# Access to the packed constants (transpose identity, causal mask, per-head scale columns) in the retention plus FFN kernel

A Trainium2 kernel in raw Bass for eight cores, reviewed for correctness before it was run.

## The reference

~~~python
import numpy as np
import jax
import jax.numpy as jnp
def _softmax(x, axis=-1):
    return jax.nn.softmax(x, axis=axis)
def _gelu(x):
    return jax.nn.gelu(x, approximate=True)
def _silu(x):
    return jax.nn.silu(x)
def _sigmoid(x):
    return jax.nn.sigmoid(x)
def _layernorm(x, axis=-1, eps=1e-5):
    m = jnp.mean(x, axis=axis, keepdims=True)
    v = jnp.var(x, axis=axis, keepdims=True)
    return (x - m) / jnp.sqrt(v + eps)
def _scatter_add(tgt, idx, src, axis=0):
    return tgt.at[idx].add(src)
def _segment_sum(src, seg, n):
    return jax.ops.segment_sum(src, seg, n)
kernel_name = 'mk_recurrent_d1_jaxref_1024_1e9bef'
def setup_inputs(seed: int = 0):
    np.random.seed(seed)
    _w = jnp.asarray
    def _L0_attn_setup():
        import jax, jax.numpy as jnp
        import numpy as np
        D_MODEL = 1024
        NUM_HEADS = 4
        KEY_DIM = 1024
        VALUE_DIM = 2048
        HEAD_QK = KEY_DIM // NUM_HEADS
        HEAD_V = VALUE_DIM // NUM_HEADS
        EPS = 1e-05
        CHUNK = 64
        ROPE_BASE = 10000.0
        def apply_rotary(q, k):
            n, d = (q.shape[1], q.shape[-1])
            inv_freq = 1.0 / ROPE_BASE ** (jnp.arange(0, d, 2, dtype=jnp.float32) / d)
            t = jnp.arange(n, dtype=jnp.float32)
            freqs = jnp.outer(t, inv_freq)
            cos = jnp.cos(freqs)[None, :, None, :]
            sin = jnp.sin(freqs)[None, :, None, :]
            def rot(x):
                x1, x2 = jnp.split(x, 2, axis=-1)
                return jnp.concatenate([x1 * cos - x2 * sin, x2 * cos + x1 * sin], axis=-1)
            return (rot(q), rot(k))
        def chunk_retention(q, k, v, gamma, chunk=CHUNK):
            B, H, N, dk = q.shape
            dv = v.shape[-1]
            NC = N // chunk
            qc = jnp.moveaxis(q.reshape(B, H, NC, chunk, dk), 2, 0)
            kc = jnp.moveaxis(k.reshape(B, H, NC, chunk, dk), 2, 0)
            vc = jnp.moveaxis(v.reshape(B, H, NC, chunk, dv), 2, 0)
            idx = jnp.arange(chunk)
            rel = idx[:, None] - idx[None, :]
            D = jnp.where(rel >= 0, gamma[:, None, None] ** rel, 0.0)
            cross_q = (gamma[:, None] ** (idx + 1))[None, :, :, None]
            cross_k = (gamma[:, None] ** (chunk - 1 - idx))[None, :, :, None]
            gC = (gamma ** chunk)[None, :, None, None]
            def step(S, qkv):
                qb, kb, vb = qkv
                attn = jnp.einsum('bhid,bhjd->bhij', qb, kb) * D[None]
                o_intra = jnp.einsum('bhij,bhjd->bhid', attn, vb)
                o_inter = jnp.einsum('bhid,bhde->bhie', qb * cross_q, S)
                S_new = gC * S + jnp.einsum('bhjd,bhje->bhde', kb * cross_k, vb)
                return (S_new, o_intra + o_inter)
            S0 = jnp.zeros((B, H, dk, dv), dtype=q.dtype)
            _, o = jax.lax.scan(step, S0, (qc, kc, vc))
            return jnp.moveaxis(o, 0, 2).reshape(B, H, N, dv)
        def rmsnorm(x, w):
            var = jnp.mean(x * x, axis=-1, keepdims=True)
            return x * jax.lax.rsqrt(var + EPS) * w
        key = jax.random.key(seed)
        ks = jax.random.split(key, 7)
        B, N = (2, 4096)
        s = 0.02
        return {'x': jax.random.normal(ks[0], (B, N, D_MODEL), dtype=jnp.float32), 'Wq': jax.random.normal(ks[1], (D_MODEL, D_MODEL), dtype=jnp.float32) * s, 'Wk': jax.random.normal(ks[2], (D_MODEL, D_MODEL), dtype=jnp.float32) * s, 'Wv': jax.random.normal(ks[3], (D_MODEL, VALUE_DIM), dtype=jnp.float32) * s, 'Wg': jax.random.normal(ks[4], (D_MODEL, VALUE_DIM), dtype=jnp.float32) * s, 'Wo': jax.random.normal(ks[5], (VALUE_DIM, D_MODEL), dtype=jnp.float32) * s, 'gn_weight': jnp.ones((HEAD_V,), dtype=jnp.float32)}
    _L0_attn_in = _L0_attn_setup()
    def _L0_ffn_setup():
        import jax, jax.numpy as jnp
        import numpy as np
        DIM = 1024
        HIDDEN = 3072
        SCALE = 1.0 / 127.0
        def _dequant(w_int, dtype):
            return w_int.astype(dtype) * jnp.asarray(SCALE, dtype)
        key = jax.random.key(seed)
        k_x, k_g, k_u, k_d = jax.random.split(key, 4)
        x = jax.random.normal(k_x, (4, 2048, DIM), dtype=jnp.float32)
        w_gate = jax.random.randint(k_g, (HIDDEN, DIM), -127, 128, dtype=jnp.int32)
        w_up = jax.random.randint(k_u, (HIDDEN, DIM), -127, 128, dtype=jnp.int32)
        w_down = jax.random.randint(k_d, (DIM, HIDDEN), -127, 128, dtype=jnp.int32)
        return {'x': x, 'w_gate': w_gate, 'w_up': w_up, 'w_down': w_down}
    _L0_ffn_in = _L0_ffn_setup()
    _d = {
        "L0_attn_x": _L0_attn_in["x"],
        "L0_attn_Wq": _L0_attn_in["Wq"],
        "L0_attn_Wk": _L0_attn_in["Wk"],
        "L0_attn_Wv": _L0_attn_in["Wv"],
        "L0_attn_Wg": _L0_attn_in["Wg"],
        "L0_attn_Wo": _L0_attn_in["Wo"],
        "L0_attn_gn_weight": _L0_attn_in["gn_weight"],
        "L0_ffn_w_gate": _L0_ffn_in["w_gate"],
        "L0_ffn_w_up": _L0_ffn_in["w_up"],
        "L0_ffn_w_down": _L0_ffn_in["w_down"],
    }
    _x0 = _d["L0_attn_x"]
    _d["L0_attn_x"] = jax.random.normal(jax.random.fold_in(jax.random.key(seed), 1), (16, 2048, 1024), dtype=_x0.dtype)
    del _x0
    return _d
def reference(L0_attn_x, L0_attn_Wq, L0_attn_Wk, L0_attn_Wv, L0_attn_Wg, L0_attn_Wo, L0_attn_gn_weight, L0_ffn_w_gate, L0_ffn_w_up, L0_ffn_w_down):
    def _L0_attn_ref(x, Wq, Wk, Wv, Wg, Wo, gn_weight):
        import jax, jax.numpy as jnp
        import numpy as np
        D_MODEL = 1024
        NUM_HEADS = 4
        KEY_DIM = 1024
        VALUE_DIM = 2048
        HEAD_QK = KEY_DIM // NUM_HEADS
        HEAD_V = VALUE_DIM // NUM_HEADS
        EPS = 1e-05
        CHUNK = 64
        ROPE_BASE = 10000.0
        def apply_rotary(q, k):
            n, d = (q.shape[1], q.shape[-1])
            inv_freq = 1.0 / ROPE_BASE ** (jnp.arange(0, d, 2, dtype=jnp.float32) / d)
            t = jnp.arange(n, dtype=jnp.float32)
            freqs = jnp.outer(t, inv_freq)
            cos = jnp.cos(freqs)[None, :, None, :]
            sin = jnp.sin(freqs)[None, :, None, :]
            def rot(x):
                x1, x2 = jnp.split(x, 2, axis=-1)
                return jnp.concatenate([x1 * cos - x2 * sin, x2 * cos + x1 * sin], axis=-1)
            return (rot(q), rot(k))
        def chunk_retention(q, k, v, gamma, chunk=CHUNK):
            B, H, N, dk = q.shape
            dv = v.shape[-1]
            NC = N // chunk
            qc = jnp.moveaxis(q.reshape(B, H, NC, chunk, dk), 2, 0)
            kc = jnp.moveaxis(k.reshape(B, H, NC, chunk, dk), 2, 0)
            vc = jnp.moveaxis(v.reshape(B, H, NC, chunk, dv), 2, 0)
            idx = jnp.arange(chunk)
            rel = idx[:, None] - idx[None, :]
            D = jnp.where(rel >= 0, gamma[:, None, None] ** rel, 0.0)
            cross_q = (gamma[:, None] ** (idx + 1))[None, :, :, None]
            cross_k = (gamma[:, None] ** (chunk - 1 - idx))[None, :, :, None]
            gC = (gamma ** chunk)[None, :, None, None]
            def step(S, qkv):
                qb, kb, vb = qkv
                attn = jnp.einsum('bhid,bhjd->bhij', qb, kb) * D[None]
                o_intra = jnp.einsum('bhij,bhjd->bhid', attn, vb)
                o_inter = jnp.einsum('bhid,bhde->bhie', qb * cross_q, S)
                S_new = gC * S + jnp.einsum('bhjd,bhje->bhde', kb * cross_k, vb)
                return (S_new, o_intra + o_inter)
            S0 = jnp.zeros((B, H, dk, dv), dtype=q.dtype)
            _, o = jax.lax.scan(step, S0, (qc, kc, vc))
            return jnp.moveaxis(o, 0, 2).reshape(B, H, N, dv)
        def rmsnorm(x, w):
            var = jnp.mean(x * x, axis=-1, keepdims=True)
            return x * jax.lax.rsqrt(var + EPS) * w
        B, N, _ = x.shape
        H = NUM_HEADS
        q1 = (x @ Wq).reshape(B, N, H, HEAD_QK)
        k1 = (x @ Wk).reshape(B, N, H, HEAD_QK)
        q1, k1 = apply_rotary(q1, k1)
        q = jnp.transpose(q1, (0, 2, 1, 3)) * HEAD_QK ** (-0.5)
        k = jnp.transpose(k1, (0, 2, 1, 3))
        v = jnp.transpose((x @ Wv).reshape(B, N, H, HEAD_V), (0, 2, 1, 3))
        gamma = 1.0 - jnp.exp2(-5.0 - jnp.arange(H, dtype=jnp.float32))
        o = chunk_retention(q, k, v, gamma)
        o = jnp.transpose(o, (0, 2, 1, 3))
        o = rmsnorm(o, gn_weight)
        g = jax.nn.silu(x @ Wg)
        o = o.reshape(B, N, VALUE_DIM) * g
        return o @ Wo
    def _L0_ffn_ref(x, w_gate, w_up, w_down):
        import jax, jax.numpy as jnp
        import numpy as np
        DIM = 1024
        HIDDEN = 3072
        SCALE = 1.0 / 127.0
        def _dequant(w_int, dtype):
            return w_int.astype(dtype) * jnp.asarray(SCALE, dtype)
        wg = _dequant(w_gate, x.dtype)
        wu = _dequant(w_up, x.dtype)
        wd = _dequant(w_down, x.dtype)
        gate = jnp.einsum('bsd,hd->bsh', x, wg)
        up = jnp.einsum('bsd,hd->bsh', x, wu)
        h = jax.nn.silu(gate) * up
        return jnp.einsum('bsh,dh->bsd', h, wd)
    x = L0_attn_x
    xn = _layernorm(x, axis=-1)
    s = _L0_attn_ref(xn, L0_attn_Wq, L0_attn_Wk, L0_attn_Wv, L0_attn_Wg, L0_attn_Wo, L0_attn_gn_weight)
    g = _silu(_L0_ffn_ref(xn, L0_ffn_w_gate, L0_ffn_w_up, L0_ffn_w_down))
    x = x + s * g
    return x
~~~

## The kernel before

This version read memory that it had not written, or went out of bounds:

~~~text
RuntimeError: Attempt to read data for sbuf tensor idm_sb_46 (id: 10) accessed memory that's potentially conflicting with
  - cst_sb_45 (line 100, 
~~~

~~~python
import numpy as np
import ml_dtypes
import concourse.bass as bass
import concourse.mybir as mybir
from concourse.bass_utils import run_bass_kernel_spmd
BF = ml_dtypes.bfloat16
F32 = mybir.dt.float32
BF16 = mybir.dt.bfloat16
I32 = mybir.dt.int32
AF = mybir.ActivationFunctionType
ALU = mybir.AluOpType
NCORE = 8
SEQ = 2
T = 2048
D = 1024
H = 4
DV = 512
KC = D // 128
HID = 3072
HM = HID // 128
NB = 4
NCH = 16
EPS = 1e-5
Q127 = 1.0 / 127.0
SQRT2 = 1.4142135623730951
MAGIC = float(0x5F3759DF)
GAMMAS = [1.0 - 2.0 ** (-5.0 - h) for h in range(H)]
GC = [g ** 128 for g in GAMMAS]
class Sem:
    def __init__(self, nc, name):
        self.h = nc.alloc_semaphore(name)
        self.n = 0
class Lane:
    def __init__(self):
        self.q = []
        self.seen = {}
    def wait(self, *toks):
        for tok in toks:
            if tok is None:
                continue
            sem, v = tok
            if v <= 0 or self.seen.get(sem, 0) >= v:
                continue
            self.seen[sem] = v
            self.q.append((None, sem, v))
    def do(self, fn, sem=None, k=1):
        self.q.append((fn, sem, k))
        if sem is None:
            return None
        sem.n += k
        return (sem, sem.n)
    def replay(self, eng):
        for fn, sem, k in self.q:
            if fn is None:
                eng.wait_ge(sem.h, k)
            else:
                ins = fn(eng)
                if sem is not None:
                    ins.then_inc(sem.h, k)
def _host_consts():
    f = np.arange(128, dtype=np.float64)
    inv_freq = 1.0 / (10000.0 ** (2.0 * f / 256.0))
    ang = np.outer(inv_freq, np.arange(T, dtype=np.float64))
    cosb = np.cos(ang).astype(BF)
    sinb = np.sin(ang).astype(BF)
    j = np.arange(128)
    idm = np.zeros((128, 256), dtype=np.float64)
    idm[:, 0:128] = np.eye(128)
    idm[:, 128:256] = (j[None, :] >= j[:, None])
    sml = np.zeros((128, 8), dtype=np.float64)
    for h in range(H):
        sml[:, h] = GAMMAS[h] ** (127.0 - j)
        c = GAMMAS[h] ** (j + 1.0) / 16.0
        sml[:, 4 + h] = 1024.0 * EPS / (c * c)
    return cosb, sinb, idm.astype(BF), sml.astype(np.float32)
def build_nc():
    nc = bass.Bass("TRN2", target_bir_lowering=False)
    DT = nc.dram_tensor
    x_d = DT("x", [SEQ * T, D], F32, kind="ExternalInput")
    wq_d = DT("wq", [H, 128, 2048], F32, kind="ExternalInput")
    wk_d = DT("wk", [H, 128, 2048], F32, kind="ExternalInput")
    wv_d = DT("wv", [H, 128, 4096], F32, kind="ExternalInput")
    wg_d = DT("wgt", [H, 128, 4096], F32, kind="ExternalInput")
    wo_d = DT("wo", [128, 16 * D], F32, kind="ExternalInput")
    gn_d = DT("gn", [128, 4], F32, kind="ExternalInput")
    fgw_d = DT("fgw", [HM, 128, D], I32, kind="ExternalInput")
    fuw_d = DT("fuw", [HM, 128, D], I32, kind="ExternalInput")
    fdw_d = DT("fdw", [128, HM * D], I32, kind="ExternalInput")
    cos_d = DT("cosb", [128, T], BF16, kind="ExternalInput")
    sin_d = DT("sinb", [128, T], BF16, kind="ExternalInput")
    cst_d = DT("cst", [128, 136], F32, kind="ExternalInput")
    wgu_bf = DT("wgu_bf", [HM, 128, 2048], BF16, kind="Internal")
    og_sp = DT("og_sp", [SEQ * NCH, 128, 2048], BF16, kind="Internal")
    out_d = DT("out", [SEQ * T, D], F32, kind="ExternalOutput")
    base = (nc.sbuf_base + 31) // 32 * 32
    room = (nc.sbuf_usable_end - base) // 32 * 32
    nc.alloc_sbuf_tensor("arena", [128, room // 2], BF16)
    pos = [base]
    def at(name, cols, dt, offset):
        return nc.alloc_sbuf_tensor_at(name, [128, cols], dt, offset=offset)
    def take(nbytes):
        o = pos[0]
        pos[0] += (nbytes + 31) // 32 * 32
        assert pos[0] <= base + room, (pos[0], base + room)
        return o
    def new(name, cols, dt):
        return at(name, cols, dt, take(cols * (4 if dt == F32 else 2)))
    cos_sb = new("cos_sb", T, BF16)
    sin_sb = new("sin_sb", T, BF16)
    o_cst = take(544)
    cst_sb = at("cst_sb", 136, F32, o_cst)
    idm_sb = at("idm_sb", 256, BF16, o_cst)
    sml_sb = at("sml_sb", 8, F32, o_cst + 512)
    gn_sb = new("gn_sb", 4, F32)
    ss_sb = new("ss_sb", 4, F32)
    st_sb = new("st_sb", 2 * 12, F32)
    mv_sb = new("mv_sb", 2 * 2, F32)
    nl_sb = new("nl_sb", 2 * 4, F32)
    nr_sb = new("nr_sb", 4 * 4, F32)
    xnT = new("xnT", KC * T, BF16)
    o_wo = take(32768)
    wo_sb = at("wo_sb", 16 * D, BF16, o_wo)
    xa = at("xa", 8 * D, F32, o_wo)
    r1 = take(24576)
    wgu = at("wgu", 6 * 2048, BF16, r1)
    r2 = take(49152)
    wd_sb = at("wd_sb", HM * D, BF16, r2)
    WB = []
    for nm, o in (("A", r1), ("B", r2), ("C", r2 + 24576)):
        WB.append((at("wq" + nm, 2048, BF16, o), at("wk" + nm, 2048, BF16, o + 4096),
                   at("wv" + nm, 4096, BF16, o + 8192), at("wg" + nm, 4096, BF16, o + 16384)))
    xn0 = at("xn0", 8 * D, BF16, r2 + 24576)
    r3 = take(24576)
    hT = at("hT", HM * 512, BF16, r3)
    BL = []
    for i in range(2):
        o = r3 + 12288 * i
        BL.append((at(f"qT{i}", 1024, BF16, o), at(f"kT{i}", 1024, BF16, o + 2048),
                   at(f"vt{i}", 2048, BF16, o + 4096), at(f"gg{i}", 2048, BF16, o + 8192)))
    z1 = take(8192)
    ogl = at("ogl", 2 * 2048, BF16, z1)
    Sb = [at("S0", 1024, BF16, z1), at("S1", 1024, BF16, z1 + 2048)]
    eraw = at("eraw", 2 * 1024, BF16, z1 + 4096)
    z2 = take(8192)
    ropeA = at("ropeA", 1024, BF16, z2)
    ropeB = at("ropeB", 1024, BF16, z2 + 2048)
    og = at("og", 4 * 512, BF16, z2 + 4096)
    z3 = take(4096)
    ktok = at("ktok", 2 * 1024, BF16, z3)
    ox = [at("ox0", D, F32, z3), at("ox1", D, F32, z2), at("ox2", D, F32, z2 + 4096)]
    z4 = take(4096)
    g2 = at("g2", D, F32, z4)
    atm = at("atm", 2 * 128, BF16, z4)
    dump = at("dump", 512, BF16, z4 + 512)
    st0 = at("st0", 4 * 12, F32, z4 + 1536)
    mv0 = at("mv0", 4 * 2, F32, z4 + 1536 + 256)
    nl0 = at("nl0", 20, F32, z4 + 1536 + 320)
    sg = new("sg", 3 * 512, BF16)
    xl = new("xl", 2 * D, F32)
    xn = new("xn", 2 * D, BF16)
    ring = [nc.alloc_psum_tensor(f"R{i}", [128, 512], F32) for i in range(4)]
    OA = nc.alloc_psum_tensor("OA", [128, 1024], F32)
    U = nc.alloc_psum_tensor("U", [128, 1024], F32)
    S = {n: Sem(nc, n) for n in (
        "pe act dve poolc const gn wo0 w0 w1 w2 w3 w4 w5 w6 w7 w8 w9 w10 w11 "
        "xl0 xl1 xa0 xa1 xa2 xa3 xa4 xa5 xa6 xa7 ox0 ox1 ox2 st0 st1 st2 "
        "ogs0 ogs1 ogs2 ogs3 kt0 kt1 xt0 xt1 xt2 xt3 ogl0 ogl1 cs0 cs1 cs2 cs3 "
        "wgu0 wgu1 wgu2 wgu3 wgu4 wgu5 wdb wdc pc0 pc1 pc2 pc3 "
        "wqA wkA wvA wgA wqB wkB wvB wgB wqC wkC wvC wgC").split()}
    PE, ACT, DVE, POOL, SP = Lane(), Lane(), Lane(), Lane(), Lane()
    sPE, sACT, sDVE, sPC = S["pe"], S["act"], S["dve"], S["poolc"]
    def dma(lane, sem, out, in_):
        return lane.do(lambda e: e.dma_start(out=out, in_=in_), sem, 16)
    def dma_t(sem, out, in_):
        return SP.do(lambda e: e.dma_start_transpose(out=out, in_=in_), sem, 16)
    ring_free = [None] * 4
    ring_i = [0]
    free = {"U": None, ("O", 0): None, ("O", 1): None}
    g2_free = [None]
    w_tok = {}
    w_use = [None] * 3
    xn_tok = {}
    xl_tok, xl_free = [None] * 2, [None] * 2
    xn_free = [None] * 2
    blk_free = [dict(q=None, k=None, v=None, g=None) for _ in range(2)]
    rope_tok, v_tok, g_tok = {}, {}, {}
    rope_last = [None]
    ox_tok, ox_free = [None] * 3, [None] * 3
    kt_tok, kt_free = {}, [None] * 2
    eraw_free = [None] * 2
    t_const = [None]
    gn_tok = [None]
    def consts():
        t_const[0] = dma(SP, S["const"], cst_sb[:, :], cst_d[:, :])
    def gn_load():
        gn_tok[0] = dma(SP, S["gn"], gn_sb[:, :], gn_d[:, :])
    cs_tok = [None] * NB
    def cs_load(n):
        for o_, i_ in ((cos_sb, cos_d), (sin_sb, sin_d)):
            cs_tok[n] = dma(SP, S[f"cs{n}"], o_[:, n * 512:(n + 1) * 512], i_[:, n * 512:(n + 1) * 512])
        return cs_tok[n]
    def rsqrt16(lane, sem, tok, v, y, a, z):
        lane.wait(tok)
        t = lane.do(lambda e: e.tensor_scalar(out=y.bitcast(I32), in0=v.bitcast(I32), scalar1=-0.5,
                                              scalar2=MAGIC, op0=ALU.mult, op1=ALU.add), sem)
        for p, q, c in ((y, z, -3.0), (z, y, -12.0)):
            lane.wait(t)
            t = lane.do(lambda e, p=p: e.tensor_scalar(out=a, in0=p, scalar1=p, scalar2=v,
                                                       op0=ALU.mult, op1=ALU.mult), sem)
            lane.wait(t)
            t = lane.do(lambda e, p=p, q=q, c=c: e.tensor_scalar(out=q, in0=a, scalar1=c, scalar2=p,
                                                                 op0=ALU.add, op1=ALU.mult), sem)
        return t
    def ln_load(s, t):
        b = t % 2
        SP.wait(xl_free[b])
        row = s * T + t * 128
        xl_tok[b] = dma(SP, S[f"xl{b}"], xl[:, b * D:(b + 1) * D], x_d[row:row + 128, :])
    def ln_norm(s, t):
        b = t % 2
        xs = xl[:, b * D:(b + 1) * D]
        DVE.wait(xl_tok[b])
        DVE.do(lambda e: e.bn_stats(out=st_sb[:, b * 12:b * 12 + 6], in_=xs[:, 0:512]))
        t0 = DVE.do(lambda e: e.bn_stats(out=st_sb[:, b * 12 + 6:b * 12 + 12], in_=xs[:, 512:1024]), sDVE)
        DVE.wait(t0)
        t1 = DVE.do(lambda e: e.bn_aggr(out=mv_sb[:, b * 2:b * 2 + 2], in_=st_sb[:, b * 12:b * 12 + 12]), sDVE)
        DVE.wait(t1)
        v_ = nl_sb[:, b * 4:b * 4 + 1]
        t2 = DVE.do(lambda e: e.tensor_scalar(out=v_, in0=mv_sb[:, b * 2 + 1:b * 2 + 2],
                                              scalar1=256.0, scalar2=256.0 * EPS, op0=ALU.mult, op1=ALU.add), sDVE)
        t2 = rsqrt16(DVE, sDVE, t2, v_, nl_sb[:, b * 4 + 1:b * 4 + 2], nl_sb[:, b * 4 + 2:b * 4 + 3],
                     nl_sb[:, b * 4 + 3:b * 4 + 4])
        DVE.wait(t2, xn_free[b])
        t3 = DVE.do(lambda e: e.tensor_scalar(out=xn[:, b * D:(b + 1) * D], in0=xs,
                                              scalar1=mv_sb[:, b * 2:b * 2 + 1],
                                              scalar2=nl_sb[:, b * 4 + 1:b * 4 + 2],
                                              op0=ALU.subtract, op1=ALU.mult), sDVE)
        xl_free[b] = t3
        return t3
    xa_tok, xa_free = [None] * 8, [None] * 8
    xn0_free = [None] * 8
    def xa_load(t):
        q = t % 8
        SP.wait(xa_free[q])
        xa_tok[q] = dma(SP, S[f"xa{q}"], xa[:, q * D:(q + 1) * D], x_d[t * 128:(t + 1) * 128, :])
        return xa_tok[q]
    st_last = [None] * 4
    def ln0_stats(t):
        c = t % 4
        xs = xa[:, (t % 8) * D:(t % 8 + 1) * D]
        DVE.wait(xa_tok[t % 8], st_last[c])
        DVE.do(lambda e: e.bn_stats(out=st0[:, c * 12:c * 12 + 6], in_=xs[:, 0:512]))
        t0 = DVE.do(lambda e: e.bn_stats(out=st0[:, c * 12 + 6:c * 12 + 12], in_=xs[:, 512:1024]), sDVE)
        DVE.wait(t0)
        st_last[c] = DVE.do(lambda e: e.bn_aggr(out=mv0[:, c * 2:c * 2 + 2],
                                                in_=st0[:, c * 12:c * 12 + 12]), sDVE)
    def ln0_chain(t, act):
        c = t % 4
        v, y, z, a, nb = (nl0[:, o + c:o + c + 1] for o in (0, 4, 8, 12, 16))
        DVE.wait(st_last[c])
        tok = DVE.do(lambda e: e.tensor_scalar(out=v, in0=mv0[:, 2 * c + 1:2 * c + 2], scalar1=256.0,
                                               scalar2=256.0 * EPS, op0=ALU.mult, op1=ALU.add), sDVE)
        tok = rsqrt16(DVE, sDVE, tok, v, y, a, z)
        if act:
            DVE.wait(tok)
            tok = DVE.do(lambda e: e.scalar_tensor_tensor(out=nb, in0=mv0[:, 2 * c:2 * c + 1],
                                                          scalar=-1.0, in1=y, op0=ALU.mult, op1=ALU.mult), sDVE)
        return tok
    def ln0_apply(t, t_chain, act):
        c, b = t % 4, t % 8
        xs = xa[:, b * D:(b + 1) * D]
        dst = xn0[:, b * D:(b + 1) * D]
        if not act:
            DVE.wait(t_chain, xn0_free[b])
            tok = DVE.do(lambda e: e.tensor_scalar(out=dst, in0=xs, scalar1=mv0[:, c * 2:c * 2 + 1],
                                                   scalar2=nl0[:, 4 + c:5 + c],
                                                   op0=ALU.subtract, op1=ALU.mult), sDVE)
        else:
            ACT.wait(t_chain, xn0_free[b])
            tok = ACT.do(lambda e: e.activation(out=dst, in_=xs, func=AF.Identity, scale=nl0[:, 4 + c:5 + c],
                                                bias=nl0[:, 16 + c:17 + c]), sACT)
        xa_free[b] = tok
        st_last[c] = tok
        return tok
    def xnT_tile(t):
        return xnT[:, :].rearrange("p (k t) -> p k t", k=KC)[:, :, t * 128:(t + 1) * 128]
    def ln_trans_pe(t, t_norm):
        r = ring_i[0] % 4
        ring_i[0] += 1
        X = ring[r][:, :].bitcast(BF16)
        PE.wait(t_const[0], t_norm, ring_free[r])
        def tr(e):
            for k in range(KC):
                ins = e.transpose(X[:, k * 128:(k + 1) * 128],
                                  xn0[:, t * D + k * 128:t * D + (k + 1) * 128], idm_sb[:, 0:128])
            return ins
        t_pe = PE.do(tr, sPE)
        xn0_free[t % 8] = t_pe
        ACT.wait(t_pe)
        ring_free[r] = ACT.do(lambda e: e.copy(out=xnT_tile(t), in_=X.rearrange("p (k t) -> p k t", k=KC)), sACT)
        xn_tok[(0, t)] = ring_free[r]
    def ln0_trans(t, t_norm):
        b = t % 8
        SP.wait(t_norm)
        xn_tok[(0, t)] = xn0_free[b] = dma_t(S[f"xt{t % 4}"], xnT_tile(t), xn0[:, b * D:(b + 1) * D])
    def ln_trans(s, t, t_norm, t_room):
        b = t % 2
        SP.wait(t_norm, t_room)
        xn_tok[(s, t)] = xn_free[b] = dma_t(S[f"xt{t % 4}"], xnT_tile(t), xn[:, b * D:(b + 1) * D])
    def group(mm, *toks, parts=((0, None),)):
        r = ring_i[0] % 4
        ring_i[0] += 1
        PE.wait(ring_free[r], *toks)
        def go(e, k0, k1):
            for k in range(k0, k1):
                l, m = mm(k)
                ins = e.matmul(ring[r][:, :], l, m, start=(k == 0), stop=(k == KC - 1))
            return ins
        for n, (k0, t_w) in enumerate(parts):
            k1 = parts[n + 1][0] if n + 1 < len(parts) else KC
            PE.wait(t_w)
            tok = PE.do(lambda e, k0=k0, k1=k1: go(e, k0, k1), sPE if k1 == KC else None)
        return r, tok
    def g_qk(s, bi, which, d):
        h, n = bi // 4, bi % 4
        wi = (0, 1, 2, 1)[h]
        w = WB[wi][which]
        r, tok = group(lambda k: (w[:, k * 256 + d * 128:k * 256 + (d + 1) * 128],
                                  xnT[:, k * T + n * 512:k * T + (n + 1) * 512]),
                       *(xn_tok[(s, 4 * n + u)] for u in range(4)), parts=w_tok[(s, h, which)])
        e0 = which * 1024 + d * 512
        ACT.wait(tok, eraw_free[which])
        t_ev = ACT.do(lambda e: e.copy(out=eraw[:, e0:e0 + 512], in_=ring[r][:, :]), sACT)
        ring_free[r] = t_ev
        if d == 1:
            rope(s, bi, which, t_ev)
    def rope(s, bi, which, t_ev):
        n, sl = bi % 4, bi % 2
        er = eraw[:, which * 1024:(which + 1) * 1024].rearrange("p (d t) -> p d t", d=2)
        c_ = cos_sb[:, n * 512:(n + 1) * 512].unsqueeze(1).to_broadcast([128, 2, 512])
        s_ = sin_sb[:, n * 512:(n + 1) * 512].unsqueeze(1).to_broadcast([128, 2, 512])
        A3 = ropeA[:, :].rearrange("p (d t) -> p d t", d=2)
        B3 = ropeB[:, :].rearrange("p (d t) -> p d t", d=2)
        dst = BL[sl][which]
        DVE.wait(cs_tok[n], t_ev, rope_last[0])
        DVE.do(lambda e: e.tensor_mul(out=A3, in0=er, in1=c_))
        t1 = DVE.do(lambda e: e.tensor_mul(out=B3, in0=er, in1=s_), sDVE)
        eraw_free[which] = t1
        DVE.wait(t1, blk_free[sl]["q" if which == 0 else "k"])
        DVE.do(lambda e: e.tensor_sub(out=dst[:, 0:512], in0=ropeA[:, 0:512], in1=ropeB[:, 512:1024]))
        rope_tok[(s, bi, which)] = DVE.do(
            lambda e: e.tensor_add(out=dst[:, 512:1024], in0=ropeA[:, 512:1024], in1=ropeB[:, 0:512]), sDVE)
        rope_last[0] = rope_tok[(s, bi, which)]
        if which == 1:
            SP.wait(rope_last[0], kt_free[sl], ox_free[0])
            kt_tok[(s, bi)] = dma_t(S[f"kt{sl}"], ktok[:, sl * 1024:(sl + 1) * 1024].rearrange("p (c t) -> p c t", c=8),
                                    dst[:, :])
    def g_vg(s, bi, which, cc):
        h, n, sl = bi // 4, bi % 4, bi % 2
        wi = (0, 1, 2, 1)[h]
        w = WB[wi][which]
        t0 = n * 512 + cc * 128
        r, tok = group(lambda k: (xnT[:, k * T + t0:k * T + t0 + 128], w[:, k * 512:(k + 1) * 512]),
                       xn_tok[(s, 4 * n + cc)], parts=w_tok[(s, h, which)])
        dst = BL[sl][which][:, cc * 512:(cc + 1) * 512]
        if which == 2:
            ACT.wait(t_const[0], tok, blk_free[sl]["v"])
            t_ev = ACT.do(lambda e: e.activation(out=dst, in_=ring[r][:, :], func=AF.Identity,
                                                 scale=sml_sb[:, h:h + 1]), sACT)
            v_tok[(s, bi, cc)] = t_ev
        else:
            ACT.wait(tok, blk_free[sl]["g"])
            t_ev = ACT.do(lambda e: e.activation(out=dst, in_=ring[r][:, :], func=AF.Silu), sACT)
            g_tok[(s, bi, cc)] = t_ev
        ring_free[r] = t_ev
        if which == 3 and cc == 3:
            w_use[wi] = tok
    def proj(s, bi, g):
        if g < 4:
            g_qk(s, bi, g // 2, g % 2)
        else:
            g_vg(s, bi, 2 if g < 8 else 3, g % 4)
    class Ret:
        def __init__(self, s):
            self.s = s
            self.m, self.u, self.o, self.st, self.sq, self.og, self.r = ({} for _ in range(7))
            self.store = [None] * 4
            self.og_room = ox_free[2]
        def where(self, i):
            h, c = i // 16, i % 16
            bi = h * 4 + c // 4
            return h, c, bi, c % 4, bi % 2
        def scores(self, i):
            h, c, bi, cc, sl = self.where(i)
            qT, kT = BL[sl][0], BL[sl][1]
            r = ring_i[0] % 4
            ring_i[0] += 1
            PE.wait(rope_tok[(self.s, bi, 0)], rope_tok[(self.s, bi, 1)], ring_free[r])
            def sc(e):
                for d in range(2):
                    o = d * 512 + cc * 128
                    ins = e.matmul(ring[r][:, 0:128], kT[:, o:o + 128], qT[:, o:o + 128],
                                   start=(d == 0), stop=(d == 1))
                return ins
            t_at = PE.do(sc, sPE)
            DVE.wait(t_const[0], t_at, self.o.get(i - 2), g2_free[0])
            a = (i % 2) * 128
            self.m[i] = DVE.do(lambda e: e.scalar_tensor_tensor(
                out=atm[:, a:a + 128], in0=ring[r][:, 0:128], scalar=float(1.0 / GC[h]),
                in1=idm_sb[:, 128:256], op0=ALU.mult, op1=ALU.mult), sDVE)
            ring_free[r] = self.m[i]
        def upd(self, i):
            h, c, bi, cc, sl = self.where(i)
            if c == 15:
                return
            vt = BL[sl][2]
            b = sl * 1024 + cc * 128
            PE.wait(kt_tok[(self.s, bi)], v_tok[(self.s, bi, cc)], free["U"])
            def um(e):
                for d in range(2):
                    ins = e.matmul(U[:, d * 512:(d + 1) * 512], ktok[:, b + d * 512:b + d * 512 + 128],
                                   vt[:, cc * 512:(cc + 1) * 512], start=True, stop=True)
                return ins
            self.u[i] = PE.do(um, sPE)
            if cc == 3 or c == 14:
                kt_free[sl] = self.u[i]
            DVE.wait(self.u[i], self.o.get(i - 1))
            dst, src = Sb[(c + 1) % 2], Sb[c % 2]
            if c == 0:
                self.st[i + 1] = DVE.do(lambda e: e.tensor_copy(out=dst[:, :], in_=U[:, :]), sDVE)
            else:
                DVE.wait(self.st[i])
                self.st[i + 1] = DVE.do(lambda e: e.scalar_tensor_tensor(
                    out=dst[:, :], in0=src[:, :], scalar=float(GC[h]), in1=U[:, :],
                    op0=ALU.mult, op1=ALU.add), sDVE)
            free["U"] = self.st[i + 1]
        def out(self, i):
            h, c, bi, cc, sl = self.where(i)
            qT, vt = BL[sl][0], BL[sl][2]
            a = (i % 2) * 128
            ob = (i % 2) * 512
            PE.wait(self.m[i], v_tok[(self.s, bi, cc)], free["O", i % 2])
            if c > 0:
                PE.wait(self.st[i])
            def om(e):
                ins = e.matmul(OA[:, ob:ob + 512], atm[:, a:a + 128], vt[:, cc * 512:(cc + 1) * 512],
                               start=True, stop=(c == 0))
                if c > 0:
                    for d in range(2):
                        o = d * 512 + cc * 128
                        ins = e.matmul(OA[:, ob:ob + 512], qT[:, o:o + 128],
                                       Sb[c % 2][:, d * 512:(d + 1) * 512], start=False, stop=(d == 1))
                return ins
            self.o[i] = PE.do(om, sPE)
            ACT.wait(self.o[i], self.og.get(i - 4), self.sq.get(i - 1), g2_free[0])
            self.sq[i] = ACT.do(lambda e: e.activation(
                out=dump[:, :], in_=OA[:, ob:ob + 512], func=AF.Square, scale=SQRT2,
                accum_out=ss_sb[:, i % 4:i % 4 + 1]), sACT)
            q = i % 4
            POOL.wait(t_const[0], self.sq[i], self.og.get(i - 4))
            v_ = nr_sb[:, 4 * q:4 * q + 1]
            t = POOL.do(lambda e: e.tensor_scalar(
                out=v_, in0=ss_sb[:, q:q + 1], scalar1=sml_sb[:, 4 + h:5 + h], scalar2=None,
                op0=ALU.add), sPC)
            self.r[i] = rsqrt16(POOL, sPC, t, v_, nr_sb[:, 4 * q + 1:4 * q + 2],
                                nr_sb[:, 4 * q + 2:4 * q + 3], nr_sb[:, 4 * q + 3:4 * q + 4])
            if cc == 3:
                for w in "qkv":
                    blk_free[sl][w] = self.o[i]
            for f in paced.get((self.s, i), ()):
                f()
        def gate(self, i):
            h, c, bi, cc, sl = self.where(i)
            gg = BL[sl][3]
            q = i % 4
            DVE.wait(self.r[i], g_tok[(self.s, bi, cc)], self.store[i % 4], self.og_room)
            b, ob = (i % 4) * 512, (i % 2) * 512
            self.og[i] = DVE.do(lambda e: e.scalar_tensor_tensor(
                out=og[:, b:b + 512], in0=OA[:, ob:ob + 512], scalar=nr_sb[:, 4 * q + 1:4 * q + 2],
                in1=gg[:, cc * 512:(cc + 1) * 512], op0=ALU.mult, op1=ALU.mult), sDVE)
            free["O", i % 2] = self.og[i]
            if cc == 3:
                blk_free[sl]["g"] = self.og[i]
            SP.wait(self.og[i])
            self.store[i % 4] = dma(SP, S[f"ogs{i % 4}"], og_sp[self.s * NCH + c, :, h * 512:(h + 1) * 512],
                                    og[:, b:b + 512])
        def slot(self, j):
            i, part = j // 3, j % 3
            if part == 0:
                if 0 <= i < 64:
                    self.upd(i)
            elif part == 1:
                if 0 <= i + 1 < 64:
                    self.scores(i + 1)
                if 0 <= i - 1 < 64:
                    self.gate(i - 1)
            else:
                if 0 <= i < 64:
                    self.out(i)
    w_src = ((wq_d, "wq"), (wk_d, "wk"), (wv_d, "wv"), (wg_d, "wg"))
    def w_load(s, h, which, j):
        wi = (0, 1, 2, 1)[h]
        src, p = w_src[which]
        POOL.wait(w_use[wi])
        if (s, h) == (0, 2):
            POOL.wait(*xn0_free)
        own = (s, h) == (0, 0)
        sem = S[f"w{(0, 2, 4, 8)[which] + j}" if own else p + "ABC"[wi]]
        tok = dma(POOL, sem, WB[wi][which][:, j * 1024:(j + 1) * 1024], src[h, :, j * 1024:(j + 1) * 1024])
        if own:
            w_tok.setdefault((s, h, which), []).append((j * (2 if which > 1 else 4), tok))
        else:
            w_tok[(s, h, which)] = [(0, tok)]
        return tok
    def w_pieces(s, h):
        return [(s, h, w, j) for w in range(4) for j in range(4 if w > 1 else 2)]
    pc_tok = [None] * 4
    def precast(m, up):
        q = m // 6
        pc_tok[q] = dma(POOL, S[f"pc{q}"], wgu_bf[m, :, up * 1024:(up + 1) * 1024], (fgw_d, fuw_d)[up][m, :, :])
    wo_tok = [None]
    def wo_load(k):
        POOL.wait(*xa_free)
        wo_tok[0] = dma(POOL, S["wo0"], wo_sb[:, k * D:(k + 1) * D], wo_d[:, k * D:(k + 1) * D])
    def wo_scale():
        POOL.wait(wo_tok[0], gn_tok[0])
        for k in range(16):
            wo_tok[0] = POOL.do(lambda e, k=k: e.tensor_scalar(
                out=wo_sb[:, k * D:(k + 1) * D], in0=wo_sb[:, k * D:(k + 1) * D],
                scalar1=gn_sb[:, k % 4:k % 4 + 1], scalar2=2.0, op0=ALU.mult, op1=ALU.mult), sPC)
    def wd_load(m):
        up = m // 12
        POOL.wait(w_use[1 + up])
        wd_tok[up] = dma(POOL, S["wdc" if up else "wdb"], wd_sb[:, m * D:(m + 1) * D], fdw_d[:, m * D:(m + 1) * D])
    paced = {}
    def pace(s, first, last, fns):
        for n, f in enumerate(fns):
            paced.setdefault((s, first + n * (last - first + 1) // len(fns)), []).append(f)
    for s_ in range(SEQ):
        for h_, first, last in ((1, 2, 11), (2, 18, 27), (3, 30, 37)):
            pace(s_, first, last, [lambda a=a: w_load(*a) for a in w_pieces(s_, h_)])
        pace(s_, 46, 61, [lambda m=m: wd_load(m) for m in range(12, 24)])
    pieces = [lambda m=m, up=up: precast(m, up) for m in range(HM) for up in range(2)]
    pace(0, 12, 17, pieces[0:12])
    pace(0, 20, 27, pieces[12:20])
    pace(0, 28, 31, pieces[20:26])
    pace(0, 32, 37, pieces[26:32])
    pace(0, 38, 45, [lambda k=k: wo_load(k) for k in range(16)])
    pace(0, 46, 61, pieces[32:48])
    wgu_tok = [None] * 6
    wgu_free = [None] * 6
    wd_tok = {}
    h_tok = {}
    sg_free = [None] * 3
    f_last = [None]
    n_wgu = [0]
    def wgu_load(m):
        q = n_wgu[0] % 6
        n_wgu[0] += 1
        SP.wait(wgu_free[q], pc_tok[m // 6])
        wgu_tok[q] = dma(SP, S[f"wgu{q}"], wgu[:, q * 2048:(q + 1) * 2048], wgu_bf[m, :, :])
    def gate_up(s, b, m, up):
        q = m % 6
        w0 = q * 2048 + up * 1024
        r, tok = group(lambda k: (wgu[:, w0 + k * 128:w0 + (k + 1) * 128],
                                  xnT[:, k * T + b * 512:k * T + (b + 1) * 512]),
                       wgu_tok[q])
        g0 = (m % 3) * 512
        if not up:
            ACT.wait(tok, sg_free[m % 3])
            t_ev = ACT.do(lambda e: e.activation(out=sg[:, g0:g0 + 512], in_=ring[r][:, :],
                                                 func=AF.Silu, scale=Q127), sACT)
            ring_free[r] = t_ev
            h_tok["g", m] = t_ev
        else:
            wgu_free[q] = tok
            DVE.wait(tok, h_tok["g", m], f_last[0])
            if b == 0:
                DVE.wait(*(blk_free[m // 12][w] for w in "qkvg"))
            t_ev = DVE.do(lambda e: e.tensor_mul(out=hT[:, m * 512:(m + 1) * 512], in0=sg[:, g0:g0 + 512],
                                                 in1=ring[r][:, :]), sDVE)
            ring_free[r] = t_ev
            sg_free[m % 3] = t_ev
            h_tok[m] = t_ev
        return tok
    ogl_tok, ogl_free = [None] * 2, [None] * 2
    def ogl_load(s, t, ret):
        q = t % 2
        SP.wait(ogl_free[q], *ret.store)
        ogl_tok[q] = dma_t(S[f"ogl{q}"], ogl[:, q * 2048:(q + 1) * 2048].rearrange("p (c t) -> p c t", c=16),
                           og_sp[s * NCH + t, :, :])
    def ox_load(s, t):
        q = t % 3
        row = s * T + t * 128
        SP.wait(ox_free[q])
        ox_tok[q] = dma(SP, S[f"ox{q}"], ox[q][:, :], x_d[row:row + 128, :])
    def tile_out(s, b, tt):
        t = b * 4 + tt
        PE.wait(free["U"], wd_tok[0], wd_tok[1])
        n_last = [None]
        def fm(e, k):
            for n in range(2):
                ins = e.matmul(U[:, n * 512:(n + 1) * 512],
                               hT[:, k * 512 + tt * 128:k * 512 + (tt + 1) * 128],
                               wd_sb[:, k * D + n * 512:k * D + (n + 1) * 512],
                               start=(k == 0), stop=(k == HM - 1))
            return ins
        for k in range(HM):
            PE.wait(h_tok[k])
            n_last[0] = PE.do(lambda e, k=k: fm(e, k), sPE if k == HM - 1 else None)
        t_f = n_last[0]
        f_last[0] = t_f
        ACT.wait(t_f, g2_free[0])
        t_g = ACT.do(lambda e: e.activation(out=g2[:, :], in_=U[:, :], func=AF.Silu,
                                            scale=Q127 * Q127), sACT)
        free["U"] = t_g
        PE.wait(ogl_tok[t % 2], wo_tok[0], free["O", 0], free["O", 1])
        pieces = [(0, 1024, OA[:, :])]
        if s == SEQ - 1 and t == NCH - 1:
            PE.wait(*ring_free)
            pieces = [(0, 512, OA[:, 0:512]), (512, 256, OA[:, 512:768]), (768, 256, ring[0][:, 0:256])]
        for c0, w, bank in pieces:
            c1 = c0 + w
            def sm(e, c0=c0, w=w, bank=bank):
                for k in range(16):
                    for c in range(0, w, 512):
                        n = min(512, w - c)
                        ins = e.matmul(bank[:, c:c + n],
                                       ogl[:, (t % 2) * 2048 + k * 128:(t % 2) * 2048 + (k + 1) * 128],
                                       wo_sb[:, k * D + c0 + c:k * D + c0 + c + n], start=(k == 0), stop=(k == 15))
                return ins
            t_s = PE.do(sm, sPE)
            ogl_free[t % 2] = t_s
            DVE.wait(t_s, t_g)
            t_m = DVE.do(lambda e, c0=c0, c1=c1, bank=bank: e.tensor_mul(out=g2[:, c0:c1], in0=g2[:, c0:c1],
                                                                         in1=bank), sDVE)
            free["O", 0] = free["O", 1] = t_m
            DVE.wait(t_m, ox_tok[t % 3])
            t_a = DVE.do(lambda e, c0=c0, c1=c1: e.tensor_add(out=ox[t % 3][:, c0:c1], in0=ox[t % 3][:, c0:c1],
                                                              in1=g2[:, c0:c1]), sDVE)
            g2_free[0] = t_a
            SP.wait(t_a)
            row = s * T + t * 128
            ox_free[t % 3] = dma(SP, S[f"st{t % 3}"], out_d[row:row + 128, c0:c1], ox[t % 3][:, c0:c1])
        return t_f, t_s
    t_dump = DVE.do(lambda e: e.memset(dump[:, :], 0.0), sDVE)
    def warm(n):
        PE.wait(t_dump)
        for _ in range(n):
            PE.do(lambda e: e.matmul(ring[3][:, 0:256], dump[:, 0:128], dump[:, 0:256], start=True, stop=True))
    def order(s):
        qk, v, g = (0, 1, 2, 3), (4, 5, 6, 7), (8, 9, 10, 11)
        if s:
            return [(bi, x) for bi in range(16) for x in qk + v + g]
        first = [(0, v), (0, qk[:2]), (1, v), (0, qk[2:]), (0, g), (1, qk), (1, g)]
        for bi in (2, 3):
            first += [(bi, v[:2]), (bi, qk), (bi, v[2:]), (bi, g)]
        first += [(bi, qk + v + g) for bi in range(4, 16)]
        return [(bi, x) for bi, xs in first for x in xs]
    ln_tok = {}
    def ln0(t, act):
        ln0_stats(t)
        ln_tok[t] = ln0_apply(t, ln0_chain(t, act), act)
    stream = []
    def in_turn(lane, fn):
        if len(stream) > 3:
            lane.wait(stream[-3])
        stream.append(fn())
    def x_turn(*ts):
        for t in ts:
            in_turn(SP, lambda: xa_load(t))
    def w_turn(which, *js):
        for j in js:
            in_turn(POOL, lambda: w_load(0, 0, which, j))
    def cs_turn(*ns):
        for n in ns:
            in_turn(SP, lambda: cs_load(n))
    x_turn(0, 1)
    consts()
    x_turn(2, 3)
    w_turn(2, 0, 1, 2, 3)
    w_turn(0, 0, 1)
    x_turn(4, 5)
    cs_turn(0)
    x_turn(6, 7)
    w_turn(1, 0, 1)
    w_turn(3, 0, 1, 2, 3)
    cs_turn(1)
    x_turn(8, 9, 10, 11)
    ACT.wait(t_dump)
    ACT.do(lambda e: e.activation(out=sg[:, 0:128], in_=dump[:, 0:128], func=AF.Silu))
    warm(50)
    ln0(0, True)
    ln_trans_pe(0, ln_tok[0])
    warm(10)
    ln0(1, True)
    ln_trans_pe(1, ln_tok[1])
    ln0(2, True)
    ln0(3, True)
    def ln0_step(p):
        if p < 2:
            ln_trans_pe(p + 2, ln_tok[p + 2])
        elif p == 3:
            ln0(4, True)
            ln0(5, False)
        elif p == 4:
            ln0(6, True)
            ln0(7, False)
        if 4 <= p < 8:
            ln_trans_pe(p, ln_tok[p])
        elif p == 11:
            cs_turn(2, 3)
            x_turn(12, 13, 14, 15)
            gn_load()
        elif 12 <= p < 36 and p % 12 in (1, 3, 5, 7):
            t = 8 + 4 * (p // 12 - 1) + (p % 12) // 2
            ln0(t, True)
            ln0_trans(t, ln_tok[t])
    late = {15: (-2,), 16: (0,), 17: (1,), 18: (2, 3), 19: (4, 5), 20: (6, 7), 21: (8,), 22: (9, 10), 23: (11,)}
    for s in range(SEQ):
        ret = Ret(s)
        for p, (bi, g) in enumerate(order(s)):
            for j in late.get(p, ()) if s == 0 and p < 24 else (p - 12,):
                ret.slot(j)
            proj(s, bi, g)
            if s == 0:
                ln0_step(p)
            bi = p // 12
            if p % 12 < 11:
                continue
            if bi >= 10:
                if bi == 10:
                    for q in range(6):
                        wgu_free[q] = w_use[0]
                    n_wgu[0] = 0
                wgu_load(bi - 10)
        for b in range(NB):
            for m in range(HM):
                for up in range(2):
                    if b == 0:
                        ret.slot(180 + 2 * m + up)
                    gu_last = gate_up(s, b, m, up)
                if m + 6 < HM:
                    wgu_load(m + 6)
                if b == 0 and 1 <= m < 13:
                    POOL.wait(h_tok["g", m])
                    wd_load(m - 1)
                if s == 0 and b == 0 and m == 13:
                    wo_scale()
                if m == 18:
                    if b == 0:
                        ogl_free[0] = ogl_free[1] = ret.o[63]
                        SP.wait(rope_tok[(s, 15, 0)], rope_tok[(s, 15, 1)], *ret.store)
                    ogl_load(s, 4 * b, ret)
                    ogl_load(s, 4 * b + 1, ret)
                    ox_load(s, 4 * b)
                    if s + 1 < SEQ:
                        if b == 0:
                            ln_load(s + 1, 0)
                            ln_load(s + 1, 1)
            if b < NB - 1:
                for m in range(6):
                    wgu_load(m)
            elif s + 1 < SEQ:
                w_use[0] = wgu_free[5]
                for a_ in w_pieces(s + 1, 0):
                    w_load(*a_)
            for tt in range(4):
                t = 4 * b + tt
                if tt < 3:
                    ox_load(s, t + 1)
                t_f, t_s = tile_out(s, b, tt)
                if tt < 2:
                    ogl_load(s, t + 2, ret)
                if s + 1 < SEQ:
                    ln_trans(s + 1, t, ln_norm(s + 1, t), gu_last)
                    if t + 2 < NCH:
                        ln_load(s + 1, t + 2)
        if s + 1 < SEQ:
            for i in range(2):
                blk_free[i] = dict(q=f_last[0], k=f_last[0], v=f_last[0], g=f_last[0])
            eraw_free[0] = eraw_free[1] = t_s
            w_use[1] = w_use[2] = f_last[0]
            DVE.wait(ox_free[1])
    SP.wait(*ox_free)
    with nc.Block() as blk:
        @blk.sync
        def _(e):
            SP.replay(e)
        @blk.tensor
        def _(e):
            PE.replay(e)
        @blk.scalar
        def _(e):
            ACT.replay(e)
        @blk.vector
        def _(e):
            DVE.replay(e)
        @blk.gpsimd
        def _(e):
            POOL.replay(e)
    return nc
_NC_CACHE = None
def kernel(L0_attn_x, L0_attn_Wq, L0_attn_Wk, L0_attn_Wv, L0_attn_Wg,
           L0_attn_Wo, L0_attn_gn_weight, L0_ffn_w_gate, L0_ffn_w_up,
           L0_ffn_w_down):
    global _NC_CACHE
    f32 = lambda a: np.asarray(a, dtype=np.float32)
    i32 = lambda a: np.asarray(a, dtype=np.int32)
    C = np.ascontiguousarray
    x = f32(L0_attn_x)
    def heads(w, n):
        return C(f32(w).reshape(KC, 128, H, n).transpose(2, 1, 0, 3).reshape(H, 128, KC * n))
    wq, wk = heads(L0_attn_Wq, 256), heads(L0_attn_Wk, 256)
    wv, wg = heads(L0_attn_Wv, 512), heads(L0_attn_Wg, 512)
    wo = C(f32(L0_attn_Wo).reshape(16, 128, D).transpose(1, 0, 2).reshape(128, 16 * D))
    gn = C(f32(L0_attn_gn_weight).reshape(4, 128).T)
    def ffn(w):
        return C(i32(w).reshape(HM, 128, KC, 128).transpose(0, 3, 2, 1).reshape(HM, 128, D))
    fgw, fuw = ffn(L0_ffn_w_gate), ffn(L0_ffn_w_up)
    fdw = C(i32(L0_ffn_w_down).T.reshape(HM, 128, D).transpose(1, 0, 2).reshape(128, HM * D))
    cosb, sinb, idm, sml = _host_consts()
    cst = np.concatenate([idm.view(np.float32), sml], axis=1)
    if _NC_CACHE is None:
        _NC_CACHE = build_nc()
    nc = _NC_CACHE
    in_maps = []
    for c in range(NCORE):
        in_maps.append({
            "x": C(x[c * SEQ:(c + 1) * SEQ].reshape(SEQ * T, D)),
            "wq": wq, "wk": wk, "wv": wv, "wgt": wg, "wo": wo, "gn": gn,
            "fgw": fgw, "fuw": fuw, "fdw": fdw,
            "cosb": cosb, "sinb": sinb, "cst": cst,
        })
    res = run_bass_kernel_spmd(nc, in_maps, core_ids=list(range(NCORE)))
    outs = [r["out"].reshape(SEQ, T, D) for r in res.results]
    return np.concatenate(outs, axis=0)
~~~

## The change

The host packs a bf16 identity, a bf16 causal mask and eight fp32 scale columns into one 136-column fp32 array, so that a single DMA brings all of them in. The change keeps one SBUF tensor, `cst_sb`, and makes `idm_sb` and `sml_sb` views of it: a bf16 bitcast of columns 0 to 127 and a plain slice of columns 128 to 135. Every read then goes through the tensor that the DMA wrote. The addresses and the rest of the schedule stay as they were.

~~~diff
--- before.py
+++ after.py
@@ -106,12 +106,11 @@
     def new(name, cols, dt):
         return at(name, cols, dt, take(cols * (4 if dt == F32 else 2)))
     cos_sb = new("cos_sb", T, BF16)
     sin_sb = new("sin_sb", T, BF16)
-    o_cst = take(544)
-    cst_sb = at("cst_sb", 136, F32, o_cst)
-    idm_sb = at("idm_sb", 256, BF16, o_cst)
-    sml_sb = at("sml_sb", 8, F32, o_cst + 512)
+    cst_sb = new("cst_sb", 136, F32)
+    idm_sb = cst_sb[:, 0:128].bitcast(BF16)
+    sml_sb = cst_sb[:, 128:136]
     gn_sb = new("gn_sb", 4, F32)
     ss_sb = new("ss_sb", 4, F32)
     st_sb = new("st_sb", 2 * 12, F32)
     mv_sb = new("mv_sb", 2 * 2, F32)
~~~

## The check

The check is the build for the chip, then a run in the instruction-level simulator with its race detector on. The run must end, and the outputs must be finite and agree with the reference within bounds. The ways it can end:

A. it passes
B. a data race: two accesses to the same memory (SBUF, PSUM or DRAM) that nothing orders, a PSUM bank conflict among them
C. a semaphore race: a wait that different increments can meet, or an increment or clear that is not ordered with a wait and can change what the wait sees
D. deadlock or hang: instructions wait on each other for ever, whether the build finds the cycle, the simulator stops, or the run times out
E. NaN or inf turns up in an output or on the way
F. wrong values: finite, but they differ from the reference by more than the check allows
G. a read of memory that was never written or still holds another tile's data, or an access out of bounds
H. the build refuses the kernel: no space, an operand or instruction that the hardware rules do not allow, or a check of the builder such as low-precision accumulation
I. the chip stops the program with an error

## The review, before the run

**The changed lines.** `cst_sb[:, 0:128].bitcast(BF16)` is 256 bf16 columns, so `idm_sb[:, 0:128]` is the identity and `idm_sb[:, 128:256]` the mask. `sml_sb[:, h:h+1]` is column 128+h. The size is 544 bytes, a multiple of 32, so no later address moves. An fp32-to-bf16 bitcast is already used on `ring[r][:, :]`. PE, ACT, DVE and POOL each wait on `t_const[0]` before reading. The ownership refusal is closed.

**Least trusted place: the start-up x stream.** `xa` has eight slots, and `xa_load` uses `q = t % 8` and waits on `xa_free[q]`. These waits are resolved while the Python runs. `x_turn(8, 9, 10, 11)` runs before `ln0(0, True)`, so `xa_free[0..3]` are still `None` and `Lane.wait` skips them.

Tiles 8 to 11 are therefore loaded over tiles 0 to 3 with no wait on a reader. `xa_tok[0]` also moves from (xa0, 16) to (xa0, 32). `ln0_stats(0)` then waits for 32 and reads slot 0 after tile 8 has landed. The same holds for slots 1 to 3.

Rows 0–511 of the first sequence on each core are thus normalised from rows 1024–1535. `ln_trans_pe` puts them in `xnT` as tiles 0–3. They feed q, k, v, the gate and the FFN for those rows, and also the state S carried to later rows. The residual is reloaded from `x_d` by `ox_load` and stays right.

The FFN weights have a spread near 0.58, so g reaches thousands and `s * g` dominates the output. At least 512 of each core's 4096 rows are finite and plainly wrong. Tiles 12–15 are safe: they load at p=11, after `ln0(4..7)` has set `xa_free[4..7]`.

**Is it a race first?** `in_turn` waits on `stream[-3]`. The chain back from x8 is 22→19→…→4→1, which reaches x1 and never x0. So no wait in that chain names the token of x0, which writes slot 0 before x8 does. The Trainium skill (DMA: Bandwidth & Descriptors) says queue order does not order the writes of two DMAs. A strict detector could report this.

However, the earlier version's refused identity read waits on `t_norm`, which needs xa0 ≥ 32. Both writes had already completed in that run without a race report. Slots 1–3 are ordered by the chain.

**Checked and found safe.**
- Start-up deadlock: the x8 chain depends only on DMAs, so waiting for xa0 ≥ 32 resolves.
- Weights: `w_use` guards A, B and C. h=1, 2 and 3 pieces are traced by p=47, 95 and 125, before p=48, 96 and 144.
- `wgu`: 24 loads per block, a multiple of 6, so `q = m % 6` matches. `pc_tok` holds the full 192 when each group is first loaded.
- `BL` against `hT`: `gate(59)` is traced at slot 181, just before the m=0 up pass that waits on it.
- `Sb`, `eraw` and `ogl`: `ogl_load` follows `o[63]`, the final rope tokens and all stores. Sequence 1 waits on `t_s`.
- `ktok`, rope buffers and `og` against `ox0..2`: covered by `ox_free` and `SP.wait(..., *ret.store)`.
- `g2` against `atm` and `dump`: covered by `g2_free`, and by `t_f` coming after `h_tok[23]`.
- PSUM: `ring_free`, `free["U"]` and `free["O", …]` guard every bank. The last tile's pieces use different banks.
- `og_sp`: one store in flight per `ogs` semaphore, all four waited before reads.
- Numerics: the −3 and −12 steps give 16·rsqrt(v). The 256 and 1024 factors and the 2.0 in `wo_scale` cancel.

**Chances.** A 4%, B 16%, C 1%, D 1%, E 1%, F 73%, G 2%, H 2%, I 0%.

Forecast: F

## The result

The version gave wrong values.

~~~text
output 0 (16, 2048, 1024): relative error 5.243e-01 (under 2e-2 is asked for); farthest at (10, 95, 349): -33705.03125 for -1.3361799716949463
~~~

## The repair

A later version passed the same check. Against the failing version:

~~~diff
--- before.py
+++ after.py
@@ -685,7 +685,6 @@
     w_turn(1, 0, 1)
     w_turn(3, 0, 1, 2, 3)
     cs_turn(1)
-    x_turn(8, 9, 10, 11)
     ACT.wait(t_dump)
     ACT.do(lambda e: e.activation(out=sg[:, 0:128], in_=dump[:, 0:128], func=AF.Silu))
     warm(50)
@@ -696,6 +695,7 @@
     ln_trans_pe(1, ln_tok[1])
     ln0(2, True)
     ln0(3, True)
+    x_turn(8, 9, 10, 11)
     def ln0_step(p):
         if p < 2:
             ln_trans_pe(p + 2, ln_tok[p + 2])
~~~

## Which parts matter

Each of these was run through the same check:

- only the part of the repair at lines 688 to 688 (from `x_turn(8, 9, 10, 11)`) of the failing version: gave wrong values ("output 0 (16, 2048, 1024): relative error 5.240e-01 (under 2e-2 is asked for); farthest at (0, 1544, 395): -13543.9404296875 for 21111.75390625")
- only the part of the repair at lines 699 to 699 (from `def ln0_step(p):`) of the failing version: gave wrong values, as before

## Why

**The fault is a buffer slot refilled before its first reader has been traced.** `xa` has eight slots. `xa_load` picks `q = t % 8`, calls `SP.wait(xa_free[q])`, and then replaces `xa_tok[q]`. Both happen while the Python runs, so the wait sees only a token that already exists.

The failing version calls `x_turn(8, 9, 10, 11)` before the first `ln0`. `xa_free[0]` to `xa_free[3]` get a value only in `ln0_apply`, by `xa_free[b] = tok`. At the call they are `None`, and `Lane.wait` drops `None`. Tiles 8 to 11 are therefore loaded over tiles 0 to 3 without waiting for a reader.

**The readers are pushed later as well.** The second load raises `xa_tok[0]` from (xa0, 16) to (xa0, 32). `ln0_stats(0)` runs `DVE.wait(xa_tok[t % 8], st_last[c])` with that later token, so it waits for both loads. It then reads tile 8 from slot 0, and `ln0_apply` reads the same bytes. Slots 1 to 3 behave the same way.

`ln_trans_pe` writes the result into `xnT` as tiles 0 to 3. On each core, rows 0–511 of the first sequence are computed from rows 1024–1535, and the retention state carries the error into later rows. Every value is finite and every wait is met, so the outcome is wrong values.

**The message agrees.** Batch 10 is sequence 0 of core 5, and row 95 lies in tile 0. The bad rows are 512 of 4096 per core. If the relative error is a ratio of norms (its definition is not shown), replacing one eighth of the rows by unrelated ones of equal size gives sqrt(2/8) = 0.5. The carried state adds a little, and the tool printed 0.5243.

**The repair moves one call to after `ln0(3, True)`.** By then `ln0(0)` to `ln0(3)` have taken the first-load tokens, at 16, and have set `xa_free[0..3]`. The refill now waits on SP for the apply that last reads each slot. This cures the fault; no check is merely silenced.

**The partial runs show that both halves are needed.**
- Removing the early call alone leaves tiles 8 to 11 unloaded. `ln0(8)` to `ln0(11)` then normalise tiles 0 to 3, which still sit in the slots. The error is 0.5240, with four tiles wrong again. The farthest point, row 1544, is in tile 12, which is loaded correctly; the state built over rows 1024–1535 reaches it.
- Adding the late call alone keeps the early overwrite, and the values stay wrong.

**The reviewed change is not the cause.** `x_turn(8, 9, 10, 11)` is already in the earlier version, whose run stopped at the conflict between `idm_sb` and `cst_sb`. The views on `cst_sb` removed that stop and let the run reach the comparison. The passing version keeps them untouched.

**Not settled.** The loads of tiles 0 and 8 both write slot 0, and no wait in the chain of `in_turn` names tile 0's load; the chain ends at tile 1's load, which SP issued after it. The failing run printed no race. Whether the detector takes the shared queue as an order, or for another reason said nothing, is not shown.

## On a chip

Yes. The semaphore waits themselves make `ln0_stats(0)` read after tile 8's load, and the same holds for slots 1 to 3, so a chip would also compute rows 0–511 from the wrong input; this rests on the code and was not run on a chip. The Trainium skill (DMA: Bandwidth & Descriptors) says that a shared queue does not order the writes of two DMAs, but here the `in_turn` waits put tile 8's load behind tile 1's full count, and by the same page each engine's increment lands only after its earlier writes, tile 0's among them.

## The review in hindsight

The review named the cause and the right letter. The deciding step was reading the tokens at the moment the Python asks for them: "`xa_free[0..3]` are still `None` and `Lane.wait` skips them", followed by "`xa_tok[0]` also moves from (xa0, 16) to (xa0, 32)". The second half makes the reader wait for tile 8's load, so the early overwrite becomes a read of the refilled slot.

It also looked beyond the changed lines, which were sound, to start-up code that the earlier version's run had never carried through to a comparison. Its predicted area, the first 512 rows of each core's first sequence, contains the reported point (10, 95, 349).

Its 16% for a race rested on an apparent gap: the chain of `in_turn` waits reaches tile 1's load and never names tile 0's. It discounted that gap from the earlier run, which had got past both loads with no race report. The failing run printed none either. There is no real flaw in its reasoning on the wrong values.

## What to carry to other kernels

When waits are recorded from Python variables as the program is traced, a refill must be traced after the reader of the slot's old contents. If it comes first, the free token is still `None` (on a later lap, that of an earlier reader) and the reader picks up the refill's token. For a ring of N slots, find the first load that wraps and check that every reader of that slot's old contents is traced before it. When a change only clears an early stop, review the rest of the kernel too, including what ran before the stop (here the early refill did), because the earlier run never reached the comparison.
